# A change to a kernel

A Trainium2 kernel in Tile for eight cores. Each change is traced through the code before it is run; then its result is given, and at the end why.

## The inputs

From the reference program:

~~~python
kernel_name = 'mk_xattn_ffn_d1_seqx_r4_959b85'
~~~

The reference program's inputs, by name, type and shape, before any split over the cores:

~~~text
x: bfloat16 [4, 512, 256]
ctx_512: bfloat16 [4, 1024, 128]
L0_xattn_Wk: bfloat16 [256, 256]
L0_xattn_bk: bfloat16 [256]
L0_xattn_Wq: bfloat16 [256, 256]
L0_xattn_bq: bfloat16 [256]
L0_xattn_Wv: bfloat16 [256, 256]
L0_xattn_bv: bfloat16 [256]
L0_xattn_Wck: bfloat16 [128, 256]
L0_xattn_bck: bfloat16 [256]
L0_xattn_Wcq: bfloat16 [256, 256]
L0_xattn_bcq: bfloat16 [256]
L0_xattn_Wcv: bfloat16 [128, 256]
L0_xattn_bcv: bfloat16 [256]
L0_xattn_Wp: bfloat16 [256, 256]
L0_xattn_bp: bfloat16 [256]
L0_ffn_router_scale: bfloat16 [256]
L0_ffn_router_w: bfloat16 [256, 8]
L0_ffn_gating_w: bfloat16 [8, 2, 512, 256]
L0_ffn_linear_w: bfloat16 [8, 512, 256]
L0_ffn_per_expert_scale: bfloat16 [8]
~~~

## The kernel

This version passes the check below.

~~~python
from concourse import bass, mybir
from concourse.kernels.custom_comms.mesh import tile_mesh_allgather_device
from concourse.kernels.custom_comms.operand import get_peer_info
from concourse.libnrt import PhysicalAddress
F32 = mybir.dt.float32
BF = mybir.dt.bfloat16
HF = mybir.dt.float16
U32 = mybir.dt.uint32
I32 = mybir.dt.int32
AF = mybir.ActivationFunctionType
ALU = mybir.AluOpType
AX = mybir.AxisListType
GROUPS = [list(range(8))]
SHIFT_SELF = 2.0
SHIFT_CROSS = 6.0
Z_MAX = 60000.0
P_MIN = 2.0 ** -17
def input_shard_spec():
    return {
        "x": (("core_a", "core_b"), None, None),
        "ctx_512": (("core_a", "core_b"), None, None),
        "L0_ffn_gating_w": (("core_a", "core_b", "hbm"), None, None, None),
    }
def peers_of(arm):
    chip = [PhysicalAddress(arm.pa.node_id, arm.pa.rid, pnc) for pnc in range(8)]
    pas = sorted(chip, key=lambda pa: pa.to_logical())
    rank = [pa.pnc for pa in pas].index(arm.pa.pnc)
    return rank, pas
def bc(ap, dim, n):
    if not isinstance(ap, bass.AP):
        ap = ap[:]
    ap = ap.unsqueeze(dim)
    sh = list(ap.shape)
    sh[dim] = n
    return ap.broadcast_to(sh)
def kernel(tc, ins, outs):
    nc = tc.nc
    out = outs[0]
    PE, V, S, G = nc.tensor, nc.vector, nc.scalar, nc.gpsimd
    pid = nc.partition_id()
    r = pid % 2
    L = lambda n: ins["L0_xattn_" + n]
    FW = lambda n: ins["L0_ffn_" + n]
    with (
        tc.sbuf_pool(name="c", bufs=1) as c,
        tc.sbuf_pool(name="p", bufs=4) as pp,
        tc.psum_pool(name="ps", bufs=2) as psp,
        tc.psum_pool(name="pa", bufs=2) as pap,
        tc.psum_pool(name="pm", bufs=2) as pmp,
        tc.manual_schedule(engines={mybir.EngineType.PE, mybir.EngineType.Activation, mybir.EngineType.Pool}),
    ):
        def slot(dt=F32):
            return psp.tile([128, 2, 512 if dt == F32 else 1024], dt, name="s" + str(dt)[-2:], tag="s")
        def misc(dt=F32):
            return pmp.tile([128, 512 if dt == F32 else 1024], dt, name="m" + str(dt)[-2:], tag="m")
        x_sb = c.tile([128, 4, 256], BF, name="x_sb")
        xv = ins["x"][0].rearrange("(t p) d -> p t d", p=128)
        ctx_sb = c.tile([128, 8, 128], BF, name="ctx_sb")
        W = {}
        for nm in ("Wk", "Wq", "Wcq", "Wck", "Wv", "Wcv", "Wp"):
            W[nm] = c.tile([128, L(nm).shape[0] // 128, 256], BF, name=nm)
        vecs = c.tile([16, 128], BF, name="vecs")
        def ldw(eng, nm):
            eng.dma_start(out=W[nm][:], in_=L(nm).rearrange("(k p) n -> p k n", p=128))
        def ldv(eng, i, t):
            eng.dma_start(out=vecs[2 * i:2 * i + 2, :], in_=t.rearrange("(k p) -> k p", p=128))
        nc.sync.dma_start(out=x_sb[:, 0:2], in_=xv[:, 0:2])
        nc.scalar.dma_start(out=x_sb[:, 2:4], in_=xv[:, 2:4])
        ldw(nc.sync, "Wq")
        nc.scalar.dma_start(out=ctx_sb[:], in_=ins["ctx_512"][0].rearrange("(p t) d -> p t d", p=128))
        ldv(nc.sync, 0, L("bq"))
        ldw(nc.scalar, "Wk")
        ldv(nc.sync, 1, L("bk"))
        ldv(nc.sync, 2, L("bcq"))
        ldv(nc.sync, 3, L("bck"))
        ldw(nc.sync, "Wck")
        ldw(nc.sync, "Wcq")
        ldw(nc.sync, "Wv")
        bvb = c.tile([128, 2, 256], BF, name="bvb")
        nc.sync.dma_start(out=bvb[:, 0], in_=bc(L("bv"), 0, 128))
        ldw(nc.sync, "Wcv")
        nc.sync.dma_start(out=bvb[:, 1], in_=bc(L("bcv"), 0, 128))
        ldv(nc.sync, 4, FW("router_scale"))
        gw = c.tile([128, 8, 256], BF, name="gw")
        nc.sync.dma_start(out=gw[:], in_=FW("gating_w")[0].rearrange("g (b p) d -> p (g b) d", p=128))
        ldw(nc.sync, "Wp")
        xo = c.tile([128, 2, 256], BF, name="xo")
        xov = ins["x"][0].rearrange("(c p two) d -> two p c d", two=2, p=128)
        nc.sync.dma_start(out=xo[:], in_=xov[bass.ds(r, 1)].squeeze(0))
        bpb = c.tile([128, 256], BF, name="bpb")
        nc.sync.dma_start(out=bpb[:], in_=bc(L("bp"), 0, 128))
        pes = c.tile([128, 8], BF, name="pes")
        nc.sync.dma_start(out=pes[:], in_=bc(FW("per_expert_scale"), 0, 128))
        rw = c.tile([128, 2, 8], BF, name="rw")
        nc.sync.dma_start(out=rw[:], in_=FW("router_w").rearrange("(k p) e -> p k e", p=128))
        lw = c.tile([128, 8, 4, 256], BF, name="lw")
        for e in range(0, 8, 2):
            nc.sync.dma_start(out=lw[:, e:e + 2], in_=FW("linear_w")[e:e + 2].rearrange("e (b p) d -> p e b d", p=128))
        half = c.tile([128, 4], F32, name="half")
        G.memset(half[:], -0.5)
        def eye(dt, nm):
            t = c.tile([128, 128], dt, name=nm)
            G.memset(t[:], 1.0)
            G.affine_select(out=t[:], in_=t[:], pattern=[[-1, 128]], compare_op=ALU.is_equal, fill=0.0, base=0,
                            channel_multiplier=1)
            return t
        hmask = c.tile([128, 8], HF, name="hmask")
        G.memset(hmask[:], 1.0)
        G.affine_select(out=hmask[:], in_=hmask[:], pattern=[[-16, 8]], compare_op=ALU.is_ge, fill=0.0, base=0,
                        channel_multiplier=1)
        G.affine_select(out=hmask[:], in_=hmask[:], pattern=[[16, 8]], compare_op=ALU.is_ge, fill=0.0, base=15,
                        channel_multiplier=-1)
        identh = eye(HF, "identh")
        ident = eye(BF, "ident")
        hmf = c.tile([128, 8, 128], HF, name="hmf")
        S.copy(out=hmf[:], in_=bc(hmask[:], 2, 128))
        idf = c.tile([128, 128], F32, name="idf")
        msk = c.tile([128, 64], HF, name="msk")
        psA = [c.tile([128, 4, 256], HF, name=f"psA{i}") for i in range(4)]
        psB = [c.tile([128, 2, 512], HF, name=f"psB{i}") for i in range(4)]
        va = c.tile([128, 4, 16, 17], HF, name="va")
        vca = c.tile([128, 8, 16, 17], HF, name="vca")
        io8 = c.tile([128, 8], F32, name="io8")
        def late_consts():
            G.tensor_copy(out=idf[:], in_=ident[:])
            tri = c.tile([128, 128], F32, name="tri")
            G.memset(tri[:], 1.0)
            G.affine_select(out=tri[:], in_=tri[:], pattern=[[1, 128]], compare_op=ALU.is_ge, fill=0.0, base=0,
                            channel_multiplier=-1)
            G.tensor_copy(out=msk[:], in_=tri[:, bass.ds(r, 64, step=2)])
            G.memset(va[:, :, :, 16:17], 1.0)
            for t in psA:
                G.memset(t[:, :, 0:64], 0.0)
            G.memset(vca[:, :, :, 16:17], 1.0)
            for t in psB:
                G.memset(t[:, :, 0:64], 0.0)
            G.iota(io8[:], pattern=[[1, 8]], base=0, channel_multiplier=0, allow_small_or_imprecise_dtypes=True)
        zw = c.tile([128, 512], HF, name="zw")
        V.memset(zw[:], 0.0)
        wps = pap.tile([128, 512], F32, name="wps", tag="av")
        def warm(n):
            for _ in range(n):
                PE.matmul(wps[:], lhsT=zw[:, 0:128], rhs=zw[:], start=True, stop=True)
        warm(9)
        def ln_stats(src_list, nm):
            n = len(src_list)
            st = c.tile([128, n, 6], F32, name=nm + "st")
            mv = c.tile([128, n, 2], F32, name=nm + "mv")
            rs = c.tile([128, n], F32, name=nm + "rs")
            ve = c.tile([128, n], F32, name=nm + "ve")
            for t in range(n):
                V.bn_stats(out=st[:, t], in_=src_list[t])
            for t in range(n):
                V.bn_aggr(out=mv[:, t], in_=st[:, t])
            V.tensor_scalar(out=ve[:], in0=mv[:, :, 1], scalar1=1e-5, scalar2=None, op0=ALU.add)
            G.tensor_tensor(out=rs[:], in0=ve[:], in1=half[:, 0:n], op=ALU.pow)
            return mv, rs
        ln1 = [ln_stats([x_sb[:, 2 * hf + t] for t in range(2)], "l1%d" % hf) for hf in range(2)]
        late_consts()
        vps = misc(BF)
        PE.transpose(vps[:, 0:8], vecs[0:8, :], ident[0:8, 0:8])
        vec = c.tile([128, 8], F32, name="vec")
        ctxT = c.tile([128, 1024], BF, name="ctxT")
        qT = {"s": c.tile([128, 2, 256], HF, name="qTs"), "c": c.tile([128, 2, 256], HF, name="qTc")}
        qz = {"s": c.tile([128, 2, 8, 256], HF, name="qzs"), "c": c.tile([128, 2, 8, 256], HF, name="qzc")}
        kT = c.tile([128, 2, 512], HF, name="kT")
        kcT = c.tile([128, 2, 1024], HF, name="kcT")
        xn = c.tile([128, 4, 256], HF, name="xn")
        xnT = c.tile([128, 2, 512], HF, name="xnT")
        V.tensor_copy(out=vec[:], in_=vps[:, 0:8])
        def norm_half(hf):
            mv, rs = ln1[hf]
            for t in range(2):
                V.tensor_scalar(out=xn[:, 2 * hf + t], in0=x_sb[:, 2 * hf + t], scalar1=mv[:, t, 0:1],
                                scalar2=rs[:, t:t + 1], op0=ALU.subtract, op1=ALU.mult)
        def xT_half(hf):
            xps = misc(HF)
            for t in range(2):
                for kc in range(2):
                    PE.transpose(xps[:, kc * 256 + t * 128:kc * 256 + t * 128 + 128],
                                 xn[:, 2 * hf + t, kc * 128:(kc + 1) * 128], identh[:])
            V.tensor_copy(out=xnT[:, :, hf * 256:hf * 256 + 256],
                          in_=xps[:, 0:512].rearrange("p (k t) -> p k t", k=2))
        def proj_q(nm, ct, ch, meng):
            b0 = 0 if nm == "s" else 4
            qp = misc()
            for kc in range(2):
                PE.matmul(qp[:, 0:128], lhsT=W["Wq" if nm == "s" else "Wcq"][:, kc, ct * 128:(ct + 1) * 128],
                          rhs=xnT[:, kc, bass.ds(r + ch * 256, 128, step=2)], start=kc == 0, stop=kc == 1)
            V.tensor_scalar(out=qT[nm][:, ct, ch * 128:ch * 128 + 128], in0=qp[:, 0:128],
                            scalar1=vec[:, b0 + ct:b0 + ct + 1], scalar2=None, op0=ALU.add)
            hn = 4 if nm == "s" and ct == 0 and ch == 0 else 8
            for h in range(0, 8, hn):
                meng.tensor_tensor(out=qz[nm][:, ct, h:h + hn, ch * 128:ch * 128 + 128],
                                   in0=bc(qT[nm][:, ct, ch * 128:ch * 128 + 128], 1, hn), in1=hmf[:, h:h + hn],
                                   op=ALU.mult)
        def proj_k(ct, hf, eng):
            kp = misc()
            for kc in range(2):
                PE.matmul(kp[:, 0:256], lhsT=W["Wk"][:, kc, ct * 128:(ct + 1) * 128],
                          rhs=xnT[:, kc, hf * 256:hf * 256 + 256], start=kc == 0, stop=kc == 1)
            o = kT[:, ct, hf * 256:hf * 256 + 256]
            if eng is V:
                V.tensor_scalar(out=o, in0=kp[:, 0:256], scalar1=vec[:, 2 + ct:3 + ct], scalar2=None, op0=ALU.add)
            else:
                S.activation(out=o, in_=kp[:, 0:256], func=AF.Identity, bias=vec[:, 2 + ct:3 + ct])
        def proj_kc(ct, hf, eng):
            kp = misc()
            PE.matmul(kp[:], lhsT=W["Wck"][:, 0, ct * 128:(ct + 1) * 128], rhs=ctxT[:, hf * 512:(hf + 1) * 512],
                      start=True, stop=True)
            o = kcT[:, ct, hf * 512:(hf + 1) * 512]
            if eng is V:
                V.tensor_scalar(out=o, in0=kp[:], scalar1=vec[:, 6 + ct:7 + ct], scalar2=None, op0=ALU.add)
            else:
                S.activation(out=o, in_=kp[:], func=AF.Identity, bias=vec[:, 6 + ct:7 + ct])
        def ev_v(dst, vp, i):
            V.tensor_tensor(out=dst, in0=vp[:].rearrange("p (t h d) -> p t h d", t=2, d=16),
                            in1=bc(bvb[:, i].rearrange("p (h d) -> p h d", d=16), 1, 2), op=ALU.add)
        def proj_v(t0):
            vp = misc()
            for t in range(2):
                for kc in range(2):
                    PE.matmul(vp[:, t * 256:(t + 1) * 256], lhsT=xnT[:, kc, (t0 + t) * 128:(t0 + t + 1) * 128],
                              rhs=W["Wv"][:, kc], start=(kc == 0 and t == 0), stop=kc == 1, skip_group_check=True)
            ev_v(va[:, t0:t0 + 2, :, 0:16], vp, 0)
        def proj_vc(t):
            vp = misc()
            for j in range(2):
                PE.matmul(vp[:, j * 256:(j + 1) * 256], lhsT=ctxT[:, (t + j) * 128:(t + j + 1) * 128],
                          rhs=W["Wcv"][:, 0], start=j == 0, stop=True, skip_group_check=True)
            ev_v(vca[:, t:t + 2, :, 0:16], vp, 1)
        norm_half(0)
        warm(2)
        xT_half(0)
        warm(2)
        proj_q("s", 0, 0, V)
        proj_k(0, 0, S)
        warm(2)
        def ctx_T():
            cps = pap.tile([128, 1024], BF, name="cps", tag="av")
            for t in range(8):
                PE.transpose(cps[:, t * 128:(t + 1) * 128], ctx_sb[:, t], ident[:])
            S.copy(out=ctxT[:], in_=cps[:])
        def bg_front():
            ctx_T()
            yield
            proj_q("s", 1, 0, V)
            proj_k(1, 0, S)
            yield
            proj_kc(0, 0, S)
            proj_kc(0, 1, S)
            yield
            proj_q("c", 0, 0, V)
            norm_half(1)
            yield
            proj_v(0)
            yield
            proj_vc(0)
            yield
            proj_vc(2)
            yield
            xT_half(1)
            yield
            proj_vc(4)
            yield
            proj_vc(6)
            yield
            proj_q("c", 1, 0, V)
            yield
            proj_kc(1, 0, V)
            yield
            proj_kc(1, 1, V)
            yield
        def bg_late():
            for ct in range(2):
                proj_q("s", ct, 1, G)
                yield
                proj_k(ct, 1, V)
                yield
            proj_v(2)
            yield
            for ct in range(2):
                proj_q("c", ct, 1, V)
                yield
        gmine = c.tile([128, 2048], BF, name="gmine")
        gT = c.tile([128, 8, 2048], BF, name="gT")
        res = c.tile([128, 2, 256], F32, name="res")
        rws = c.tile([128, 2, 2, 8], BF, name="rws")
        def bg_w():
            for kc in range(2):
                gp = misc(BF)
                for b in range(8):
                    PE.transpose(gp[:, b * 128:b * 128 + 128], gw[:, b, kc * 128:(kc + 1) * 128], ident[:])
                V.tensor_copy(out=gmine[:, kc * 1024:(kc + 1) * 1024], in_=gp[:])
                yield
            tile_mesh_allgather_device(tc, gT[:], gmine[:], "R p f -> S p R f", replica_groups=GROUPS)
            vps = misc(BF)
            PE.transpose(vps[:, 0:10], vecs[0:10, :], ident[0:10, 0:10])
            vecb = c.tile([128, 2], BF, name="vecb")
            V.tensor_copy(out=vecb[:], in_=vps[:, 8:10])
            rwf = c.tile([128, 2, 8], F32, name="rwf")
            V.tensor_tensor(out=rwf[:], in0=rw[:], in1=bc(vecb[:, 0:2], 2, 8), op=ALU.mult)
            V.tensor_copy(out=rws[:, :, 0], in_=rwf[:])
            V.tensor_tensor(out=rws[:, :, 1], in0=rwf[:], in1=rws[:, :, 0], op=ALU.subtract)
            for ch in range(2):
                G.tensor_tensor(out=res[:, ch], in0=xo[:, ch], in1=bpb[:], op=ALU.add)
            yield
        def score(dst, nm, kt, h, k0, q0, n):
            ct, hh = h // 8, h % 8
            PE.matmul(dst, lhsT=kt[:, ct, k0 * 128:(k0 + 1) * 128], rhs=qz[nm][:, ct, hh, q0:q0 + n], start=True,
                      stop=True, skip_group_check=True)
        class Acc:
            def __init__(self, vt):
                self.t = pap.tile([128, 16, 17], F32, name="av", tag="av")
                self.vt, self.first = vt, True
            def run(self, jobs):
                for h, P, kb in jobs:
                    PE.matmul(self.t[:, h, :], lhsT=P, rhs=self.vt[:, kb, h, :], start=self.first, stop=True,
                              skip_group_check=True)
                    self.first = False
        def do_exp(o, i, shift):
            S.activation(out=o, in_=i, func=AF.Exp, scale=0.25, bias=-shift)
        def domask(pt, n):
            dv = pt[:, :, 64:192].rearrange("p h (a b) -> p h a b", a=2)
            G.tensor_tensor(out=dv, in0=dv, in1=bc(bc(msk[:], 1, 2), 1, n), op=ALU.mult)
        def unit_selfA(u):
            sl = slot()
            pt = psA[u % 4]
            hs = range(4 * u, 4 * u + 4)
            for i, h in enumerate(hs):
                o = (i % 2) * 192
                score(sl[:, i // 2, o:o + 64], "s", kT, h, 1, 64, 64)
                score(sl[:, i // 2, o + 64:o + 192], "s", kT, h, 0, 0, 128)
            do_exp(pt[:, :, 64:256].rearrange("p (a b) c -> p a b c", a=2),
                   sl[:, :, 0:384].rearrange("p a (b c) -> p a b c", b=2), SHIFT_SELF)
            domask(pt, 4)
            return [(h, pt[:, i, 128 * j:128 * j + 128], 1 - j) for i, h in enumerate(hs) for j in range(2)]
        def unit_selfB(u):
            sl = slot()
            pt = psB[u % 4]
            hs = range(2 * u, 2 * u + 2)
            for i, h in enumerate(hs):
                score(sl[:, i, 0:64], "s", kT, h, 3, 192, 64)
                score(sl[:, i, 64:192], "s", kT, h, 2, 128, 128)
                score(sl[:, i, 192:320], "s", kT, h, 0, 128, 128)
                score(sl[:, i, 320:448], "s", kT, h, 1, 128, 128)
            do_exp(pt[:, :, 64:512], sl[:, :, 0:448], SHIFT_SELF)
            domask(pt, 2)
            return [(h, pt[:, i, 128 * j:128 * j + 128], kb) for i, h in enumerate(hs)
                    for j, kb in enumerate((3, 2, 0, 1))]
        def unit_cross(ch, h):
            sl = slot()
            for k in range(8):
                score(sl[:, k // 4, (k % 4) * 128:(k % 4) * 128 + 128], "c", kcT, h, k, ch * 128, 128)
            pt = pp.tile([128, 2, 512], HF, name="pc")
            do_exp(pt[:], sl[:], SHIFT_CROSS)
            return [(h, pt[:, k // 4, (k % 4) * 128:(k % 4) * 128 + 128], k) for k in range(8)]
        rcs = c.tile([128, 4, 16], F32, name="rcs")
        def normalize(acc, nm):
            rc = rcs[:, ("s0", "c0", "s1", "c1").index(nm)]
            y = c.tile([128, 16, 16], F32, name="y" + nm)
            V.reciprocal(out=rc, in_=acc.t[:, :, 16])
            V.tensor_tensor(out=y[:], in0=acc.t[:, :, 0:16], in1=bc(rc, 2, 16), op=ALU.mult)
            return y
        ycB = c.tile([128, 16, 16], F32, name="ycB")
        yB = c.tile([128, 2, 128], F32, name="yB")
        yTB = c.tile([128, 2, 2, 128], BF, name="yTB")
        def half_norm(acc, k):
            rc = rcs[:, 3, 8 * k:8 * k + 8]
            V.reciprocal(out=rc, in_=acc.t[:, 8 * k:8 * k + 8, 16])
            V.tensor_tensor(out=ycB[:, 8 * k:8 * k + 8], in0=acc.t[:, 8 * k:8 * k + 8, 0:16], in1=bc(rc, 2, 16),
                            op=ALU.mult)
            V.tensor_tensor(out=yB[:, k], in0=ycB[:, 8 * k:8 * k + 8].rearrange("p a b -> p (a b)"),
                            in1=ys["s1"][:, 8 * k:8 * k + 8].rearrange("p a b -> p (a b)"), op=ALU.add)
        def half_T(k):
            yp = misc()
            PE.transpose(yp[:, 0:128], yB[:, k], idf[:])
            V.tensor_copy(out=yTB[:, 0, k], in_=yp[:, 0:128])
            V.tensor_tensor(out=yTB[:, 1, k], in0=yp[:, 0:128], in1=yTB[:, 0, k], op=ALU.subtract)
        x2 = c.tile([128, 2, 256], F32, name="x2")
        fT = c.tile([128, 2, 256], HF, name="fT")
        fL = c.tile([128, 2, 256], HF, name="fL")
        NBG = 5
        xs = c.tile([128, 8 - NBG, 2, 128], HF, name="xs")
        cbs = c.tile([128, 8, 128], BF, name="cbs")
        fin = c.tile([128, 2, 256], BF, name="fin")
        lnf, cws = {}, {}
        def post(ch, ys, yc):
            y = c.tile([128, 256], F32, name="y" + str(ch))
            V.tensor_tensor(out=y[:], in0=ys[:].rearrange("p a b -> p (a b)"),
                            in1=yc[:].rearrange("p a b -> p (a b)"), op=ALU.add)
            yield
            yield from post_y(ch, y[:], str(ch))
        def post_y(ch, y, n):
            Q0 = ch * 128
            yT = c.tile([128, 2, 256], BF, name="yT" + n)
            yp = misc()
            for kc in range(2):
                PE.transpose(yp[:, kc * 128:(kc + 1) * 128], y[:, kc * 128:(kc + 1) * 128], idf[:])
            V.tensor_copy(out=yT[:, 0], in_=yp[:, 0:256])
            V.tensor_tensor(out=yT[:, 1], in0=yp[:, 0:256], in1=yT[:, 0], op=ALU.subtract)
            yield
            op = misc()
            for j in range(4):
                PE.matmul(op[:, 0:256], lhsT=yT[:, j // 2, (j % 2) * 128:(j % 2) * 128 + 128], rhs=W["Wp"][:, j % 2],
                          start=j == 0, stop=j == 3)
            V.tensor_tensor(out=x2[:, ch], in0=op[:, 0:256], in1=res[:, ch], op=ALU.add)
            mv, rs = ln_stats([x2[:, ch]], "l2" + n)
            xf = c.tile([128, 256], F32, name="xf" + n)
            V.tensor_scalar(out=xf[:], in0=x2[:, ch], scalar1=mv[:, 0, 0:1], scalar2=rs[:, 0:1], op0=ALU.subtract,
                            op1=ALU.mult)
            lnf[ch] = (mv, rs)
            yield
            fp = misc()
            for kc in range(2):
                PE.transpose(fp[:, kc * 128:kc * 128 + 128], xf[:, kc * 128:(kc + 1) * 128], idf[:])
            fpv = fp[:, 0:256].rearrange("p (a b) -> p a b", a=2)
            V.tensor_copy(out=fT[:, :, Q0:Q0 + 128], in_=fpv)
            V.tensor_tensor(out=fL[:, :, Q0:Q0 + 128], in0=fpv, in1=fT[:, :, Q0:Q0 + 128], op=ALU.subtract)
            yield
        def router(ch, n=None):
            again = n is not None
            n = n or str(ch)
            Q0 = ch * 128
            mv, rs = lnf[ch]
            lp = misc()
            for j in range(4):
                PE.matmul(lp[:, 0:16], lhsT=(fT, fL)[j // 2][:, j % 2, Q0:Q0 + 128],
                          rhs=rws[:, j % 2].rearrange("p a b -> p (a b)"), start=j == 0, stop=j == 3)
            ms = c.tile([128, 2], F32, name="ms" + n)
            V.tensor_tensor(out=ms[:, 0:1], in0=rs[:], in1=rs[:], op=ALU.mult)
            V.tensor_tensor(out=ms[:, 0:1], in0=ms[:, 0:1], in1=mv[:, :, 1], op=ALU.mult)
            V.tensor_scalar(out=ms[:, 0:1], in0=ms[:, 0:1], scalar1=1e-6, scalar2=None, op0=ALU.add)
            G.tensor_tensor(out=ms[:, 1:2], in0=ms[:, 0:1], in1=half[:, 0:1], op=ALU.pow)
            lg2 = c.tile([128, 2, 8], F32, name="lg2" + n)
            lg = c.tile([128, 8], F32, name="lg" + n)
            V.tensor_copy(out=lg2[:], in_=lp[:, 0:16].rearrange("p (b e) -> p b e", b=2))
            V.tensor_tensor(out=lg[:], in0=lg2[:, 0], in1=lg2[:, 1], op=ALU.add)
            mx = c.tile([128, 8], F32, name="mx" + n)
            mi = c.tile([128, 8], U32, name="mi" + n)
            mif = c.tile([128, 2], F32, name="mif" + n)
            V.max(out=mx[:], in_=lg[:])
            dd = c.tile([128, 1], F32, name="dd" + n)
            V.tensor_tensor(out=dd[:], in0=mx[:, 0:1], in1=mx[:, 1:2], op=ALU.subtract)
            V.tensor_tensor(out=dd[:], in0=dd[:], in1=ms[:, 1:2], op=ALU.mult)
            V.max_index(out=mi[:], in_max=mx[:], in_values=lg[:])
            V.tensor_copy(out=mif[:], in_=mi[:, 0:2])
            yield
            th = c.tile([128, 1], F32, name="th" + n)
            S.activation(out=th[:], in_=dd[:], func=AF.Tanh, scale=1.0 / 32.0)
            c2 = c.tile([128, 2], F32, name="c2" + n)
            V.tensor_scalar(out=c2[:, 0:1], in0=th[:], scalar1=0.5, scalar2=0.5, op0=ALU.mult, op1=ALU.add)
            V.tensor_scalar(out=c2[:, 1:2], in0=th[:], scalar1=-0.5, scalar2=0.5, op0=ALU.mult, op1=ALU.add)
            oh = c.tile([128, 2, 8], F32, name="oh" + n)
            for k in range(2):
                V.tensor_scalar(out=oh[:, k], in0=io8[:], scalar1=mif[:, k:k + 1], scalar2=c2[:, k:k + 1],
                                op0=ALU.is_equal, op1=ALU.mult)
            cwf = c.tile([128, 8], F32, name="cwf" + n)
            V.tensor_tensor(out=cwf[:], in0=oh[:, 0], in1=oh[:, 1], op=ALU.add)
            if ch == 1 or again:
                cw = c.tile([128, 8], F32, name="cw" + n)
                V.tensor_tensor(out=cw[:], in0=cwf[:], in1=pes[:], op=ALU.mult)
                cws[ch] = cw
                yield
                return
            cw = c.tile([128, 8], BF, name="cw" + n)
            V.tensor_tensor(out=cw[:], in0=cwf[:], in1=pes[:], op=ALU.mult)
            yield
            for e0 in (4, 0):
                cb = misc()
                for e in range(4):
                    PE.matmul(cb[:, e * 128:e * 128 + 128], lhsT=cw[:, e0 + e:e0 + e + 1].broadcast_to([128, 128]),
                              rhs=ident[:], start=True, stop=True, skip_group_check=True)
                V.tensor_copy(out=cbs[:, e0:e0 + 4], in_=cb[:].rearrange("p (e t) -> p e t", e=4))
            for e in range(NBG, 8):
                G.tensor_tensor(out=xs[:, e - NBG], in0=fT[:, :, 0:128], in1=bc(cbs[:, e], 1, 2), op=ALU.mult)
            yield
        def gate(dst, e, g, hb, ch, first, scaled=True):
            for kc in range(2):
                w0 = kc * 1024 + g * 512 + hb * 128
                PE.matmul(dst, lhsT=gT[:, e, w0:w0 + 128],
                          rhs=xs[:, e - NBG, kc] if (g == 1 and ch == 0 and scaled and e >= NBG) else fT[:, kc, ch * 128:(ch + 1) * 128],
                          start=(kc == 0 and first), stop=kc == 1, skip_group_check=True)
        GA = c.tile([128, NBG, 2, 4, 128], BF, name="GA")
        def gates_bg(g):
            for e in range(NBG):
                for hp in range(2):
                    gb = misc()
                    for b in range(2):
                        gate(gb[:, b * 128:(b + 1) * 128], e, g, 2 * hp + b, 0, b == 0)
                    o, i = GA[:, e, g, 2 * hp:2 * hp + 2], gb[:, 0:256].rearrange("p (a b) -> p a b", a=2)
                    if g:
                        V.tensor_tensor(out=o, in0=i, in1=bc(cbs[:, e], 1, 2), op=ALU.mult)
                    else:
                        V.tensor_copy(out=o, in_=i)
                    yield
        def gates_direct(e, ch, scaled=True):
            gp = slot()
            for g in range(2):
                for hb in range(4):
                    gate(gp[:, g, hb * 128:(hb + 1) * 128], e, g, hb, ch, hb == 0, scaled)
            ge = pp.tile([128, 512], BF, name="ge")
            S.activation(out=ge[:], in_=gp[:, 0], func=AF.Gelu_apprx_tanh)
            a2 = pp.tile([128, 4, 128], BF, name="a2")
            V.tensor_tensor(out=a2[:].rearrange("p a b -> p (a b)"), in0=gp[:, 1], in1=ge[:], op=ALU.mult)
            return a2
        def down(dst, at, e, first, last):
            for hb in range(4):
                PE.matmul(dst, lhsT=at[:, hb], rhs=lw[:, e, hb], start=(first and hb == 0), stop=(last and hb == 3),
                          skip_group_check=True)
        def true_max_pass():
            brow = c.tile([1, 4, 256], BF, name="brow", tag="psB0")
            for i, nm in enumerate(("bq", "bk", "bcq", "bck")):
                nc.sync.dma_start(out=brow[:, i], in_=L(nm)[:].unsqueeze(0))
            ones = c.tile([1, 512], BF, name="ones")
            G.memset(ones[:], 1.0)
            jm = c.tile([128, 513], F32, name="jm", tag="va")
            G.iota(jm[:], pattern=[[1, 513]], base=-1, channel_multiplier=-2, allow_small_or_imprecise_dtypes=True)
            nmask = c.tile([128, 2, 512], F32, name="nmask", tag="gmine")
            for ch in range(2):
                V.tensor_scalar(out=nmask[:, ch], in0=jm[:, bass.ds((pid + 1) % 2, 512)], scalar1=256.0 * ch,
                                scalar2=-1e30, op0=ALU.is_gt, op1=ALU.mult)
            qf = c.tile([16, 2, 256], F32, name="qf", tag="psA3")
            kf = c.tile([16, 512], F32, name="kf", tag="psA2")
            kcf = c.tile([16, 1024], F32, name="kcf", tag="gw")
            vf = c.tile([128, 12, 16], F32, name="vf")
            sm = c.tile([128, 512], F32, name="sm", tag="psA1")
            pf = c.tile([128, 1024], F32, name="pf", tag="kcT")
            pT = c.tile([128, 8, 128], F32, name="pT", tag="vca")
            st = c.tile([128, 4], F32, name="stf")
            yf = c.tile([128, 2, 256], F32, name="yf", tag="kT")
            with tc.For_i(0, 16, 1) as h:
                hd = bass.ds(h * 16, 16)
                def proj(dst, nm, bi, src, n):
                    ps = misc()
                    for kc in range(len(src)):
                        PE.matmul(ps[0:16, 0:n], lhsT=W[nm][:, kc, hd], rhs=src[kc], start=kc == 0, stop=False)
                    PE.matmul(ps[0:16, 0:n], lhsT=brow[:, bi, hd], rhs=ones[:, 0:n], start=False, stop=True)
                    V.tensor_copy(out=dst, in_=ps[0:16, 0:n])
                own = [xnT[:, kc, bass.ds(r, 256, step=2)] for kc in range(2)]
                proj(qf[:, 0], "Wq", 0, own, 256)
                proj(qf[:, 1], "Wcq", 2, own, 256)
                proj(kf[:], "Wk", 1, [xnT[:, kc] for kc in range(2)], 512)
                for hf in range(2):
                    proj(kcf[:, hf * 512:hf * 512 + 512], "Wck", 3, [ctxT[:, hf * 512:hf * 512 + 512]], 512)
                vp = misc()
                for b in range(12):
                    o = vp[:, b * 16:b * 16 + 16]
                    if b < 4:
                        for kc in range(2):
                            PE.matmul(o, lhsT=xnT[:, kc, b * 128:b * 128 + 128], rhs=W["Wv"][:, kc, hd],
                                      start=b == 0 and kc == 0, stop=False, skip_group_check=True)
                    else:
                        PE.matmul(o, lhsT=ctxT[:, (b - 4) * 128:(b - 3) * 128], rhs=W["Wcv"][:, 0, hd], start=False,
                                  stop=False, skip_group_check=True)
                    PE.matmul(o, lhsT=ones[:, 0:128], rhs=bvb[0:1, int(b >= 4), hd], start=False, stop=True,
                              skip_group_check=True)
                V.tensor_copy(out=vf[:].rearrange("p a b -> p (a b)"), in_=vp[:, 0:192])
                for ch in range(2):
                    for typ in range(2):
                        sl = slot()
                        for i in range(typ + 1):
                            PE.matmul(sl[:, i], lhsT=qf[:, typ, ch * 128:ch * 128 + 128],
                                      rhs=(kcf if typ else kf)[:, i * 512:i * 512 + 512], start=True, stop=True)
                        if typ:
                            src = sl[:].rearrange("p a b -> p (a b)")
                        else:
                            V.tensor_tensor(out=sm[:], in0=sl[:, 0], in1=nmask[:, ch], op=ALU.add)
                            src = sm[:]
                        n = 512 * (typ + 1)
                        V.tensor_reduce(out=st[:, 0:1], in_=src, axis=AX.X, op=ALU.max)
                        V.tensor_scalar(out=st[:, 1:2], in0=st[:, 0:1], scalar1=-0.25, scalar2=None, op0=ALU.mult)
                        S.activation(out=pf[:, 0:n], in_=src, func=AF.Exp, scale=0.25, bias=st[:, 1:2])
                        V.tensor_reduce(out=st[:, 2:3], in_=pf[:, 0:n], axis=AX.X, op=ALU.add)
                        V.reciprocal(out=st[:, 3:4], in_=st[:, 2:3])
                        for b4 in range(typ + 1):
                            tp = misc()
                            for b in range(4):
                                PE.transpose(tp[:, b * 128:b * 128 + 128],
                                             pf[:, b4 * 512 + b * 128:b4 * 512 + b * 128 + 128], idf[:])
                            V.tensor_copy(out=pT[:, b4 * 4:b4 * 4 + 4].rearrange("p a b -> p (a b)"), in_=tp[:])
                        ap = misc()
                        for b in range(n // 128):
                            PE.matmul(ap[:, 0:16], lhsT=pT[:, b], rhs=vf[:, 4 * typ + b], start=b == 0,
                                      stop=b == n // 128 - 1)
                        if typ:
                            V.scalar_tensor_tensor(out=yf[:, ch, hd], in0=ap[:, 0:16], scalar=st[:, 3:4],
                                                   in1=yf[:, ch, hd], op0=ALU.mult, op1=ALU.add)
                        else:
                            V.tensor_scalar(out=yf[:, ch, hd], in0=ap[:, 0:16], scalar1=st[:, 3:4], scalar2=None,
                                            op0=ALU.mult)
            af = c.tile([128, 2, 256], F32, name="af", tag="psA0")
            for ch in range(2):
                for _ in post_y(ch, yf[:, ch], "f%d" % ch):
                    pass
                for _ in router(ch, "f%d" % ch):
                    pass
                V.tensor_copy(out=af[:, ch], in_=x2[:, ch])
            with tc.For_i(0, 8, 1) as e:
                for ch in range(2):
                    a = gates_direct(e, ch, scaled=False)
                    ob = misc()
                    down(ob[:, 0:256], a, e, True, True)
                    V.scalar_tensor_tensor(out=af[:, ch], in0=ob[:, 0:256], scalar=cws[ch][:, bass.ds(e, 1)],
                                           in1=af[:, ch], op0=ALU.mult, op1=ALU.add)
            V.tensor_copy(out=fin[:], in_=af[:])
        def run(*gens):
            for g in gens:
                yield from g
        def step():
            next(bg[0], None)
        def postA():
            pA, rt = post(0, ys["s0"], ys["c0"]), router(0)
            gts = run(gates_bg(0), gates_bg(1))
            for n in (1, 2, 3, 1):
                next(pA)
                for _ in range(n):
                    yield
            for i in range(14):
                if i in (0, 2, 6):
                    next(rt)
                next(gts, None)
                if i in (1, 7, 8, 10, 11, 12):
                    next(gts, None)
                yield
        units = [("s0", lambda u=u: unit_selfA(u)) for u in range(4)]
        units += [("c0", lambda h=h: unit_cross(0, h)) for h in range(16)]
        units += [("s1", lambda u=u: unit_selfB(u)) for u in range(8)]
        units += [("c1", lambda h=h: unit_cross(1, h)) for h in range(16)]
        bg = [run(bg_front(), bg_w(), bg_late())]
        n_unit = 0
        acc, cur, ys = None, None, {}
        def retire(p):
            nonlocal acc, cur
            key, js = p
            if key != cur:
                if cur is not None:
                    ys[cur] = normalize(acc, cur)
                    if cur == "c0":
                        for _ in bg[0]:
                            pass
                        bg[0] = postA()
                acc, cur = Acc(va if key[0] == "s" else vca), key
            acc.run(js)
            if key == "c1":
                nB[0] += 1
                if nB[0] == 8:
                    half_norm(acc, 0)
                if nB[0] == 11:
                    half_T(0)
        nB = [0]
        fifo = []
        for key, fn in units:
            fifo.append((key, fn()))
            n_unit += 1
            for _ in range(2 if n_unit <= 3 else 1):
                step()
            if len(fifo) > 2:
                retire(fifo.pop(0))
        for _ in bg[0]:
            pass
        def gates_part(gp, e, ch, pairs):
            for g, hb, first in pairs:
                gate(gp[:, g, hb * 128:(hb + 1) * 128], e, g, hb, ch, first)
        allp = [(g, hb, hb == 0) for g in range(2) for hb in range(4)]
        g5 = slot()
        retire(fifo[0])
        gates_part(g5, 5, 0, allp[0:4])
        retire(fifo[1])
        gates_part(g5, 5, 0, allp[4:8])
        accB1 = acc
        zin = c.tile([128, 4, 16], F32, name="zin")
        nkey = c.tile([128, 4, 16], F32, name="nkey")
        onef = c.tile([128, 1], HF, name="onef")
        G.memset(onef[:], 1.0)
        G.memset(nkey[:, 1:4:2], 1024.0)
        for ch in range(2):
            G.iota(nkey[:, 2 * ch], pattern=[[0, 16]], base=256 * ch + 2, channel_multiplier=2,
                   allow_small_or_imprecise_dtypes=True)
        zok = c.tile([128, 4, 16], F32, name="zok")
        nok = c.tile([128, 8], F32, name="nok")
        noks = c.tile([128, 8, 8], F32, name="noks")
        nall = c.tile([128, 1], HF, name="nall")
        nok_i = c.tile([1, 1], I32, name="nok_i")
        recv = c.tile([128, 2, 8, 256], BF, name="recv")
        ov = out.rearrange("b (c p two) d -> c p b two d", two=2, p=128)
        def gather(cc, ch):
            for arm in tc.SwitchCoreId([mybir.EngineType.Pool, mybir.EngineType.SP, mybir.EngineType.Activation] if ch else
                                       [mybir.EngineType.Pool, mybir.EngineType.SP]):
                rank, pas = peers_of(arm)
                if rank:
                    info = get_peer_info(pas[rank], pas[0])
                    cc.remote_dma(recv[:, ch, rank], fin[:, ch], remote_sem=cc.sems[ch], pid=info.peer_pid,
                                  routing_id=info.peer_routing_id, dma_engine_mask=info.peer_dma_mask)
                else:
                    cc.wait_entry_barrier(synchronizes=[recv[:, ch]])
                    inc = sum(bin(get_peer_info(pas[q], pas[0]).peer_dma_mask).count("1") for q in range(1, 8))
                    nc.sync.dma_start(out=ov[ch, :, 0, 0], in_=fin[:, ch])
                    cc.wait_inc(cc.sems[ch], inc, acquire=[recv[:, ch]])
                    rv = recv[:, ch].rearrange("p (b two) d -> p b two d", two=2)
                    nc.sync.dma_start(out=ov[ch, :, 2:4], in_=rv[:, 2:4])
                    (nc.scalar if ch else nc.sync).dma_start(out=ov[ch, :, 1], in_=rv[:, 1])
                    nc.sync.dma_start(out=ov[ch, :, 0, 1], in_=recv[:, ch, 1])
        def act_part(gp, a2, lo, hi):
            ge = pp.tile([128, 512], BF, name="ge")
            S.activation(out=ge[:, lo:hi], in_=gp[:, 0, lo:hi], func=AF.Gelu_apprx_tanh)
            V.tensor_tensor(out=a2[:].rearrange("p a b -> p (a b)")[:, lo:hi], in0=gp[:, 1, lo:hi],
                            in1=ge[:, lo:hi], op=ALU.mult)
        def check_counts(cc):
            G.tensor_tensor(out=zin[:], in0=rcs[:], in1=nkey[:], op=ALU.mult)
            G.tensor_scalar(out=zin[:], in0=zin[:], scalar1=1.0 / P_MIN, scalar2=None, op0=ALU.is_le)
            G.tensor_scalar(out=zok[:], in0=rcs[:], scalar1=1.0 / Z_MAX, scalar2=None, op0=ALU.is_gt)
            G.tensor_tensor(out=zok[:], in0=zok[:], in1=zin[:], op=ALU.mult)
            zf = zok[:].rearrange("p a b -> p (a b)")
            for n in (32, 16, 8):
                G.tensor_tensor(out=zf[:, 0:n], in0=zf[:, 0:n], in1=zf[:, n:2 * n], op=ALU.add)
            G.tensor_copy(out=nok[:], in_=zf[:, 0:8])
            cc.remote_dma_broadcast_einops(noks[:], nok[:], remote_sem=cc.sems[2], repeat="R p f -> S p R f")
            cc.wait_inc(cc.sems[2], 16, acquire=[noks[:]])
        def tail(cc):
            gel = c.tile([128, NBG, 4, 128], BF, name="gel")
            def at_mul(e):
                V.tensor_tensor(out=gel[:, e], in0=GA[:, e, 1], in1=gel[:, e], op=ALU.mult)
            def gelu_bg(lo, hi):
                S.activation(out=gel[:, lo:hi], in_=GA[:, lo:hi, 0], func=AF.Gelu_apprx_tanh)
            def gelu_of(gp):
                ge = pp.tile([128, 512], BF, name="ge")
                S.activation(out=ge[:], in_=gp[:, 0], func=AF.Gelu_apprx_tanh)
                return ge
            def mul_of(gp, ge):
                a2 = pp.tile([128, 4, 128], BF, name="a2")
                V.tensor_tensor(out=a2[:].rearrange("p a b -> p (a b)"), in0=gp[:, 1], in1=ge[:], op=ALU.mult)
                return a2
            half_norm(accB1, 1)
            ge5 = gelu_of(g5)
            g6 = slot()
            gates_part(g6, 6, 0, allp[0:4])
            half_T(1)
            gelu_bg(0, 2)
            a5 = mul_of(g5, ge5)
            gates_part(g6, 6, 0, allp[4:8])
            op = misc()
            for j in range(4):
                PE.matmul(op[:, 0:256], lhsT=yTB[:, j % 2, j // 2], rhs=W["Wp"][:, j // 2], start=j == 0, stop=j == 3)
            ge6 = gelu_of(g6)
            V.tensor_tensor(out=x2[:, 1], in0=op[:, 0:256], in1=res[:, 1], op=ALU.add)
            mv, rs = ln_stats([x2[:, 1]], "l21")
            lnf[1] = (mv, rs)
            gelu_bg(2, 4)
            g7 = slot()
            gates_part(g7, 7, 0, allp)
            ge7 = gelu_of(g7)
            at_mul(0)
            at_mul(1)
            gelu_bg(4, 5)
            oA = pap.tile([128, 256], F32, name="oA", tag="av")
            down(oA[:], a5, 5, True, False)
            down(oA[:], gel[:, 0], 0, False, False)
            xf = c.tile([128, 256], F32, name="xf1")
            V.tensor_scalar(out=xf[:], in0=x2[:, 1], scalar1=mv[:, 0, 0:1], scalar2=rs[:, 0:1], op0=ALU.subtract,
                            op1=ALU.mult)
            fp = misc()
            for kc in range(2):
                PE.transpose(fp[:, kc * 128:kc * 128 + 128], xf[:, kc * 128:(kc + 1) * 128], idf[:])
            fpv = fp[:, 0:256].rearrange("p (a b) -> p a b", a=2)
            a6 = mul_of(g6, ge6)
            V.tensor_copy(out=fT[:, :, 128:256], in_=fpv)
            down(oA[:], gel[:, 1], 1, False, False)
            V.tensor_tensor(out=fL[:, :, 128:256], in0=fpv, in1=fT[:, :, 128:256], op=ALU.subtract)
            at_mul(2)
            at_mul(3)
            rB = router(1)
            gp = slot()
            gates_part(gp, 0, 1, allp)
            ge = gelu_of(gp)
            a7 = mul_of(g7, ge7)
            next(rB)
            prev = mul_of(gp, ge)
            down(oA[:], a6, 6, False, False)
            check_counts(cc)
            next(rB)
            at_mul(4)
            accB = x2[:, 1]
            for e in range(8):
                if e < 7:
                    nxt = pp.tile([128, 4, 128], BF, name="a2")
                    halves = ((0, 1), (2, 3)) if e == 6 else ((0, 1, 2, 3),)
                    for hs in halves:
                        gp = slot()
                        gates_part(gp, e + 1, 1, [(g, hb, hb == hs[0]) for g in range(2) for hb in hs])
                        act_part(gp, nxt, hs[0] * 128, (hs[-1] + 1) * 128)
                if e == 0:
                    down(oA[:], gel[:, 2], 2, False, False)
                    down(oA[:], gel[:, 3], 3, False, False)
                if e == 1:
                    down(oA[:], a7, 7, False, False)
                    down(oA[:], gel[:, 4], 4, False, True)
                    V.tensor_tensor(out=fin[:, 0], in0=oA[:], in1=x2[:, 0], op=ALU.add)
                ob = misc()
                down(ob[:, 0:256], prev, e, True, True)
                o = fin[:, 1] if e == 7 else c.tile([128, 256], F32, name=f"accB{e % 2}")[:]
                V.scalar_tensor_tensor(out=o, in0=ob[:, 0:256], scalar=cws[1][:, e:e + 1], in1=accB, op0=ALU.mult,
                                       op1=ALU.add)
                if e == 1:
                    with nc.allow_low_precision(reason="counts up to 512 are exact in fp16"):
                        V.tensor_reduce(out=nall[:], in_=noks[:], axis=AX.XY, op=ALU.add)
                if e == 2:
                    np_ = misc()
                    PE.matmul(np_[0:1, 0:1], lhsT=nall[:], rhs=onef[:], start=True, stop=True)
                    V.tensor_copy(out=nok_i[:], in_=np_[0:1, 0:1])
                accB, prev = o, nxt
            return nc.values_load(nok_i[0:1, 0:1], min_val=0, max_val=65536)
        with tc.collective(replica_groups=GROUPS, shared_outs=[recv[:], noks[:]], sems=3) as cc:
            with tc.manual_schedule(engines={mybir.EngineType.DVE}):
                n_ok = tail(cc)
            with tc.If(n_ok >= 65536) as cmp:
                gather(cc, 0)
                gather(cc, 1)
            with cmp.Else():
                true_max_pass()
                gather(cc, 0)
                gather(cc, 1)
~~~

## The check

Each version is built for the chip and then run in the instruction-level simulator with its race detector on. The run must end, and the outputs must be finite and agree with the reference within bounds. A version can fail by a data race, a semaphore race, a deadlock, NaN or inf, wrong values, a read of memory that it has not written, or a refusal by the build. The simulator fills memory that was never written with NaN and refuses most reads of bytes that still belong to an earlier tile. Tile gives a tile its slot at its first write; tiles of one tag take their slots in the order in which the code first writes them, while other ready work may be reordered; a deadlock over slots is found when the kernel is built.

## Change 1, to the kernel above

~~~diff
--- before.py
+++ after.py
@@ -37,8 +37,6 @@
     nc = tc.nc
     out = outs[0]
     PE, V, S, G = nc.tensor, nc.vector, nc.scalar, nc.gpsimd
-    pid = nc.partition_id()
-    r = pid % 2
     L = lambda n: ins["L0_xattn_" + n]
     FW = lambda n: ins["L0_ffn_" + n]
     with (
@@ -49,6 +47,8 @@
         tc.psum_pool(name="pm", bufs=2) as pmp,
         tc.manual_schedule(engines={mybir.EngineType.PE, mybir.EngineType.Activation, mybir.EngineType.Pool}),
     ):
+        pid = nc.partition_id()
+        r = pid % 2
         def slot(dt=F32):
             return psp.tile([128, 2, 512 if dt == F32 else 1024], dt, name="s" + str(dt)[-2:], tag="s")
         def misc(dt=F32):
@@ -242,18 +242,19 @@
                 PE.transpose(cps[:, t * 128:(t + 1) * 128], ctx_sb[:, t], ident[:])
             S.copy(out=ctxT[:], in_=cps[:])
         def bg_front():
-            ctx_T()
-            yield
             proj_q("s", 1, 0, V)
             proj_k(1, 0, S)
             yield
-            proj_kc(0, 0, S)
+            ctx_T()
+            yield
+            proj_v(0)
+            yield
+            proj_kc(0, 0, V)
+            yield
+            proj_q("c", 0, 0, V)
+            yield
             proj_kc(0, 1, S)
-            yield
-            proj_q("c", 0, 0, V)
             norm_half(1)
-            yield
-            proj_v(0)
             yield
             proj_vc(0)
             yield
@@ -653,7 +654,7 @@
         for key, fn in units:
             fifo.append((key, fn()))
             n_unit += 1
-            for _ in range(2 if n_unit <= 3 else 1):
+            for _ in range(2 if n_unit <= 4 else 1):
                 step()
             if len(fifo) > 2:
                 retire(fifo.pop(0))
~~~

### Trace

1. Hunks in order.
 - Hunk 1 moves `pid = nc.partition_id()` and `r = pid % 2` from before the `with` into it, under the pools and `manual_schedule`. It touches registers and every later index in `r` or `pid`.
 - Hunk 2 reorders `bg_front`: `proj_q("s",1,0)`/`proj_k(1,0)` go ahead of `ctx_T`, `proj_v(0)` comes earlier, `proj_kc(0,0)` evacuates on V instead of S, the two `proj_kc(0,*)` are split, and `norm_half(1)` sits with `proj_kc(0,1,S)`. It touches `misc` (tag "m", 2 slots), `cps` (tag "av", 2 slots), `ctxT`, `kcT`, `va`, `qz`, `xn`.
 - Hunk 3 gives two steps after units 1 to 4 rather than 1 to 3.

2. Hunk 1: is a use ahead of the definition? The first use of `r` is `xov[bass.ds(r, 1)]`, after the new lines. `late_consts`, `proj_q` and `true_max_pass` come later. The `tc.collective` block and its `Else` lie inside the same `with`, so `(pid + 1) % 2` still has its name and scope. On the three manually scheduled engines the loads now stand at the head of program order, ahead of every consumer. How `partition_id` is lowered is not printed, and the Trainium skill does not say; no printed line depends on its being outside.

3. Step numbering of the new `bg_front`: 1 q/k s ct1; 2 ctx_T; 3 v0; 4 kc00; 5 q c ct0; 6 kc01 and norm_half(1); 7 vc0; 8 vc2; 9 xT_half(1); 10 vc4; 11 vc6; 12 q c ct1; 13 kc10; 14 kc11. That is 14 segments against 13. Steps done after unit n: 2, 4, 6, 8, then n+4; previously n+3 from n=3. The additional step cancels the additional segment.

4. First trips, with reads checked against writes.
 - Unit 1, `unit_selfA(0)`, heads 0–3: ct 0, made before `bg`. Steps 1, 2 follow.
 - Unit 2, heads 4–7: ct 0. `proj_q("s",0,0,V)` fills `qz` in two groups of 4, so heads 4–7 are written. Steps 3, 4.
 - Unit 3, heads 8–11: ct 1, `qz` and `kT` from step 1. Key blocks 0, 1 are columns 0–255, the range `proj_k(1,0)` writes. Steps 5, 6, then `retire` of unit 1 reads `va[:, 0:2]`: step 3 wrote columns 0:16, and column 16 came from `late_consts`.
 - Unit 4: ct 1 again. Steps 7, 8; unit 2 retires.

5. Cross units. Unit 5 is `unit_cross(0, 0)`: it reads all 1024 columns of `kcT` ct 0, halves written in steps 4 and 6, and `qz["c"]` ct 0 from step 5. `ctxT` was produced at step 2, before its first reader at step 4. Unit 5 retires at n=7 after step 11, and the four `proj_vc` ran at 7, 8, 10, 11, so all eight blocks of `vca` exist. Unit 13 (h=8) needs ct 1: steps 12–14 finish at n=10.

6. Does the second half arrive? `norm_half(1)` at step 6 precedes `xT_half(1)` at 9. `bg_w` takes 15–17, `bg_late` 18–24, ending at n=20. Unit 21 is the first `unit_selfB` and needs `qz["s"]` ch 1 and `kT` hf 1: made at steps 18–21. Its `va` blocks 2, 3 come from step 22, ahead of the retirement at n=23. The c0-to-s1 change drains `bg[0]` too.

7. Can the slots lock? Tag "av": `wps`, `cps` at step 2, then the first `Acc` at n=3. That `Acc` takes the slot of `wps`, whose last matmul is `warm(2)` before the units. The next `Acc` takes that of `cps`, freed by `S.copy(out=ctxT[:]...)`, issued between exp 1 and exp 2. This order is unchanged.
 Tag "m": step 1's two tiles free through V and S; v0 waits for q's V read, kc00 for k's S read, which stands after exp 1 only. Then q c waits on v0's V, kc01 on kc00's V, vc0 on q c's V. PE, ACT and Pool each keep code order and every wait points to an earlier line, so no cycle forms. Tag "s": unit 3 needs exp 1, which precedes all of these on ACT.

8. Operand of the new V evacuation: `V.tensor_scalar(out=o, in0=kp[:], scalar1=vec[:, 6 + ct:7 + ct]...)` has one PSUM input, an fp32 [P,1] scalar and an fp16 SBUF output. The PSUM page allows a single PSUM tensor input on VectorE. `vec` column 6 is filled from `vps[:, 0:8]`, the transposed eight rows. The value is the same bias add, so numbers hold.

9. Ordering between V writing one half of `kcT` and S the other: disjoint columns, and Tile tracks each against the PE read. PSUM tiles of tag "m" fill a whole bank each, so V and S reading different tiles meet different banks.

10. Weighing: nothing found. The riskiest access is the first `Acc.run` on `va`, closed by `proj_v(0)` at step 3; next is unit 5 on `kcT`, closed by steps 4 and 6. What remains open is only the lowering of the moved `partition_id`. The forecast is a pass.

Verdict before the run: it passes the check (chance of passing: 88 in 100).

### Result

The version passed the check.

## Why change 1 passed

A near version read memory that it had not written, or went out of bounds:

~~~text
concourse.bass_interp.WorkerFailure: Worker process crashed during simulation: 1 (exit code 1), 2 (exit code 1), 3 (exit code 1), 4 (exit code 1), 5 (exit code 1), 6 (exit code 1), 7 (exit code 1), 8 (exit code 1)
Worker 1 raised RuntimeError: Attempt to read data for sbuf tensor vca_186 (id: 39) accessed memory that's partially uninitialized
(The other workers' errors are in this exception's `raised`, and on stderr.)
~~~

From that version to this one:

~~~diff
--- before.py
+++ after.py
@@ -655,5 +655,5 @@
             fifo.append((key, fn()))
             n_unit += 1
-            for _ in range(2 if n_unit <= 3 else 1):
+            for _ in range(2 if n_unit <= 4 else 1):
                 step()
             if len(fifo) > 2:
~~~

The tightest place is the first retirement of a cross unit. `unit_cross(0, 0)` is unit 5; `if len(fifo) > 2` retires it at n=7. Its eight jobs read `self.vt[:, kb, h, :]` for kb 0 to 7, so all of `vca` must already have been written.

The reordered `bg_front` has 14 segments instead of 13, which puts `proj_vc(6)`, the writer of blocks 6 and 7, at segment 11 instead of 10. With `2 if n_unit <= 4`, 2·4+3 = 11 steps have run by n=7, and `step()` stands before `retire`. The write comes just in time, with no segment to spare.

The near version differs only in that bound. With `<= 3`, 2·3+4 = 10 steps have run by n=7, so `proj_vc(6)` follows the read. `vca` column 16 is set by `G.memset(vca[:, :, :, 16:17], 1.0)`, but columns 0:16 of blocks 6 and 7 are not, which fits "vca_186 ... partially uninitialized". The message gives no block, but by the step count they are the only blocks not yet written: segments 7, 8 and 10 have filled blocks 0 to 5.

The deciding rule comes from code and message: a read placed ahead of its write in the code gets no dependency on that write. The kernel before the change has `<= 3` with `proj_vc(6)` at segment 10, also with no slack.

On a chip. No chip run of this version is shown, and a pass in the simulator leaves that open.

The trace in hindsight. The forecast was right. Step 5 decided it: "Unit 5 retires at n=7 after step 11, and the four `proj_vc` ran at 7, 8, 10, 11", resting on step 3's count of 14 segments against 13; both recount correctly.

Step 10 is false: "The riskiest access is the first `Acc.run` on `va`", then unit 5 on `kcT`. `proj_v(0)` is segment 3 and six segments have run when `va` is read at n=3. `kcT` needs segment 6 and eight have run. `vca` needs segment 11 and exactly 11 have run, so it was the tightest, and step 10 omits it.

Steps 2 and 10 left the lowering of `partition_id` open; the pass settles it for the build and simulator.

To carry over. When a change splits or reorders segments of a generator stepped between units, recount for each consumer how many steps have run before its first read, and look first at the one with no segment to spare.
